# A change to a kernel

A Trainium2 kernel in raw Bass. Each change is traced through the code before it is run; then its result is given, and at the end why.

## The inputs

From the reference program:

~~~python
kernel_name = 'mk_cond_resid_d2_seqx_r4_56b5e0'
_drawn_inputs = setup_inputs
def setup_inputs(seed: int=0):
    np.random.seed(seed)
    _w = jnp.asarray
    def _rec_inputs():
        import jax
        import jax.numpy as jnp
        _rk = jax.random.key(seed)
        x = -0.000125 + 0.9999 * jax.random.normal(jax.random.fold_in(_rk, 1), (128, 64, 512), jnp.float32)
        _lenS = 64 - jax.random.randint(jax.random.fold_in(_rk, 7), (128,), 0, max(1, 64 // 4) + 1, jnp.int32)
        _lenS2 = 64 - jax.random.randint(jax.random.fold_in(_rk, 8), (128,), 0, max(1, 64 // 4) + 1, jnp.int32)
        cond_2048 = 0.000782532 + 0.100527 * jax.random.normal(jax.random.fold_in(_rk, 11), (128, 512), jnp.float32)
        return (x, cond_2048)
    x, cond_2048 = _rec_inputs()
    def _L0_cond_setup():
        import jax, jax.numpy as jnp
        import numpy as np
        key = jax.random.key(seed)
        k1, k2, k3 = jax.random.split(key, 3)
        B, L, D, K = (4, 1024, 512, 4)
        x = jax.random.normal(k1, (B, L, D), dtype=jnp.float32)
        w = jax.random.normal(k2, (K, 1, D), dtype=jnp.float32) * 0.1
        b = jax.random.normal(k3, (D,), dtype=jnp.float32) * 0.1
        return {'x': x, 'w': w, 'b': b}
    _L0_cond_all = _L0_cond_setup()
    _L0_cond_in = {k: v for k, v in _L0_cond_all.items() if k in ('b',)}
    del _L0_cond_all
    def _L1_cond_setup():
        import jax, jax.numpy as jnp
        import numpy as np
        B, T, D = (16, 128, 512)
        key = jax.random.key(seed)
        k0, k1, k2, k3 = jax.random.split(key, 4)
        scale = 1.0 / np.sqrt(D)
        return {'initial_state': jax.random.normal(k0, (B, D), jnp.float32), 'inputs': jax.random.normal(k1, (B, T, D), jnp.float32), 'W_ih': jax.random.normal(k2, (D, 3 * D), jnp.float32) * scale, 'W_hh': jax.random.normal(k3, (D, 3 * D), jnp.float32) * scale, 'b_ih': jnp.zeros((3 * D,), jnp.float32), 'b_hh': jnp.zeros((3 * D,), jnp.float32)}
    _L1_cond_all = _L1_cond_setup()
    _L1_cond_in = {k: v for k, v in _L1_cond_all.items() if k in ('W_ih', 'W_hh', 'b_ih', 'b_hh')}
    del _L1_cond_all
    return {'x': x, 'cond_2048': cond_2048, 'L0_cond_b': _L0_cond_in['b'], 'L1_cond_W_ih': _L1_cond_in['W_ih'], 'L1_cond_W_hh': _L1_cond_in['W_hh'], 'L1_cond_b_ih': _L1_cond_in['b_ih'], 'L1_cond_b_hh': _L1_cond_in['b_hh']}
def setup_inputs(seed=0):
    import zlib
    import numpy as np
    out = dict(_drawn_inputs(seed))
    spreads = {'L1_cond_b_ih': (0.0, 0.1), 'L1_cond_b_hh': (0.0, 0.272)}
    factors = {}
    for name, (base, spread) in spreads.items():
        noise = np.random.default_rng([zlib.crc32(name.encode()), seed]).standard_normal(out[name].shape)
        drawn = base * np.exp(spread * noise) if base else spread * noise
        out[name] = jnp.asarray(drawn.astype(out[name].dtype))
    for name, factor in factors.items():
        out[name] = (out[name] * factor).astype(out[name].dtype)
    return out
~~~

## The kernel

This version passes the check below.

~~~python
from contextlib import ExitStack
import concourse.bass as bass
from concourse import mybir
P = 128
F32 = mybir.dt.float32
F32R = mybir.dt.float32r
ALU = mybir.AluOpType
ACT = mybir.ActivationFunctionType
KW = 4
RING = 4
SLICE = 32
PIECE = 8
BANK = 512
def conv_residual_gru(
    nc: bass.Bass,
    x: bass.AP,
    taps: bass.AP,
    conv_b: bass.AP,
    w_ih: bass.AP,
    w_hh: bass.AP,
    b_ih: bass.AP,
    b_hh: bass.AP,
    out: bass.AP,
):
    B, T, D = x.shape
    K = taps.shape[0]
    NG = w_ih.shape[1]
    assert B == P and 2 * T == P and NG == 3 * D and D == 4 * P == BANK and K >= T and taps.shape[1] == D
    KB = D // P
    CH = D // (2 * P)
    GROUPS = P // SLICE
    PIECES = SLICE // PIECE
    NPIECE = CH * GROUPS * PIECES
    BPAIRS = BANK // P
    NBANK = CH * P // BPAIRS
    PBANKS = PIECE // BPAIRS
    STRIPS = P // SLICE
    def x_strip(k, q):
        c, g = k // 2, k % 2 * 2 + q // 2
        return c * 2 * P + q % 2 * P + g * SLICE
    R, Z, N = 0, D, 2 * D
    CHUNK_BANKS, GROUP_BANKS = NBANK // CH, NBANK // (CH * GROUPS)
    HALF_U = T // 2
    GCOLS = T * 2 * SLICE
    tap_rows = nc.dram_tensor("tap_rows", [2 * T, D], F32, kind="Internal").ap()
    xres = nc.dram_tensor("xres", [GROUPS, B, T, 2 * SLICE], F32, kind="Internal").ap()
    top = [2048]
    def place(name, cols, dtype=F32, parts=P):
        t = nc.alloc_sbuf_tensor_at(name, [parts, cols], dtype, offset=top[0])
        top[0] += cols * KW
        return t
    x0_at = top[0]
    x_sb = [place(f"x_sb{c}", B * P) for c in range(CH)]
    x1_at = x0_at + B * P * KW
    toep1_at = top[0]
    toep1 = place("toep1", T * P)
    diag_at = top[0]
    diag = [place(f"diag{n}", PIECE * P) for n in range(2)]
    conv_bias = place("conv_bias", D)
    ident = place("ident", P)
    h = place("h", D)
    toep0_at = top[0]
    toep0 = place("toep0", T * P)
    toep = [toep0, toep1]
    stage_at = top[0]
    stage_odd = place("stage_odd", GCOLS)
    assert top[0] <= nc.SBUF_PARTITION_SIZE_BYTES - 64
    top[0] = toep1_at + HALF_U * P * KW
    stage_even = place("stage_even", GCOLS)
    assert top[0] <= diag_at
    top[0] = x0_at
    kept = place("kept", GROUPS * GCOLS)
    assert top[0] <= x1_at
    top[0] = stage_at
    lag0 = place("lag0", D, parts=1)
    zeros = place("zeros", D, parts=T)
    top[0] = toep0_at
    raw = [place(f"w_{name}_raw", KB * NG) for name in ("ih", "hh")]
    assert top[0] <= stage_at + GCOLS * KW
    top[0] = x1_at
    hi, lo = [], []
    for name in ("ih", "hh"):
        hi.append(place(f"w_{name}_hi", KB * NG, F32R))
        lo.append(place(f"w_{name}_lo", KB * NG, F32R))
    assert top[0] <= diag_at
    top[0] = diag_at
    hT_hi, hT_lo, xT_hi, xT_lo = (place(n, D, F32R) for n in ("hT_hi", "hT_lo", "xT_hi", "xT_lo"))
    xt = [place("xt0", D)]
    assert top[0] <= diag_at + (2 * PIECE * P + D) * KW
    top[0] = toep0_at
    xt += [place(f"xt{n}", D) for n in range(1, RING)]
    out_t = [place(f"out_t{n}", D) for n in range(RING)]
    pre_r, pre_z, r, z, n_gate = (place(n, D) for n in ("pre_r", "pre_z", "r", "z", "n_gate"))
    new_h, new_x, reset_h, pre_n = (place(n, D) for n in ("new_h", "new_x", "reset_h", "pre_n"))
    h_less_n = place("h_less_n", D)
    bias_ih, bias_hh = place("bias_ih", NG), place("bias_hh", NG)
    assert top[0] <= stage_at + GCOLS * KW
    def stage(g):
        if g >= GROUPS:
            return kept[:, (g - GROUPS) * GCOLS:(g - GROUPS + 1) * GCOLS]
        return (stage_odd if g % 2 else stage_even)[:, :]
    ctx = ExitStack()
    with ctx:
        bank = [ctx.enter_context(nc.psum_tensor(f"bank{n}", [P, BANK], F32)) for n in range(8)]
        ps_r, ps_z, ps_in, ps_hn, ps_xT, ps_hT = bank[:6]
        def sem(name):
            return ctx.enter_context(nc.semaphore(name))
        lag0_loaded = sem("lag0_loaded")
        lag0_plus_one = sem("lag0_plus_one")
        zeros_set = sem("zeros_set")
        tap_rows_stored = sem("tap_rows_stored")
        x_loaded = [sem(f"x_loaded{c}") for c in range(CH)]
        toep_loaded = [sem(f"toep_loaded{c}") for c in range(CH)]
        bias_loaded = sem("bias_loaded")
        diag_zeroed = sem("diag_zeroed")
        ident_set = sem("ident_set")
        diag_ready = sem("diag_ready")
        conv_done = sem("conv_done")
        stage_ready = sem("stage_ready")
        xres_stored = [sem(f"xres_stored{n}") for n in ("_even", "_odd")]
        toep_zeroed = [sem(f"toep_zeroed{n}") for n in range(2)]
        raw_loaded = [sem(f"raw_loaded_{name}") for name in ("ih", "hh")]
        w_hi_ready = sem("w_hi_ready")
        w_lo_ready = sem("w_lo_ready")
        h0_loaded = sem("h0_loaded")
        gate_bias_loaded = sem("gate_bias_loaded")
        bias_rz_ready = sem("bias_rz_ready")
        xt_loaded = [sem(f"xt_loaded{n}") for n in range(RING)]
        xT_done = sem("xT_done")
        xT_hi_ready = sem("xT_hi_ready")
        xT_lo_ready = sem("xT_lo_ready")
        hT_done = sem("hT_done")
        hT_hi_ready = sem("hT_hi_ready")
        hT_lo_ready = sem("hT_lo_ready")
        gi_done = sem("gi_done")
        gh_r_done = sem("gh_r_done")
        gh_n_done = sem("gh_n_done")
        gh_z_done = sem("gh_z_done")
        new_x_ready = sem("new_x_ready")
        pre_r_ready = sem("pre_r_ready")
        r_ready = sem("r_ready")
        new_h_ready = sem("new_h_ready")
        reset_h_ready = sem("reset_h_ready")
        pre_n_ready = sem("pre_n_ready")
        n_ready = sem("n_ready")
        h_less_n_ready = sem("h_less_n_ready")
        pre_z_ready = sem("pre_z_ready")
        z_ready = sem("z_ready")
        z_part_ready = sem("z_part_ready")
        h_ready = sem("h_ready")
        out_ready = sem("out_ready")
        out_stored = [sem(f"out_stored{n}") for n in range(RING)]
        ROUNDS = T // RING
        assert T % RING == 0 and ROUNDS >= 3
        def rounds(eng, first, body):
            if first:
                for u in range(RING):
                    body(0, u)
            with eng.Fori(1 if first else 0, ROUNDS - 1) as i:
                for u in range(RING):
                    body(i, u)
            for u in range(RING):
                body(ROUNDS - 1, u)
        def last(i, u):
            return not isinstance(i, bass.RuntimeValue) and i == ROUNDS - 1 and u == RING - 1
        def thirds(k):
            return [slice(c, c + D) for c in range(k * NG, (k + 1) * NG, D)]
        block = ctx.enter_context(nc.Block())
        def load_toeplitz(eng, c, part):
            for half in range(2):
                ch = (2 * c + half) * P
                rows = T - part * HALF_U
                src = tap_rows[part * HALF_U:, ch:ch + P]
                src = bass.AP(src.tensor, src.offset, [[D, rows], [D, HALF_U], [1, P]])
                cols = slice(part * HALF_U * P, (part + 1) * HALF_U * P)
                eng.dma_start(toep[c][half * T:half * T + rows, cols].rearrange("s (u i) -> s u i", i=P),
                              src).then_inc(toep_loaded[c], 16)
        def zero_toeplitz(eng, c, half):
            eng.memset(toep[c][half * T + HALF_U:(half + 1) * T, HALF_U * P:T * P], 0.0).then_inc(toep_zeroed[half], 1)
        @block.sync
        def _(sp):
            def load_x(c, b0, b1):
                for half in range(2):
                    ch = (2 * c + half) * P
                    sp.dma_start(
                        x_sb[c][half * T:(half + 1) * T, b0 * P:b1 * P].rearrange("s (b i) -> s b i", i=P),
                        x[b0:b1, :, ch:ch + P].rearrange("b s i -> s b i"),
                    ).then_inc(x_loaded[c], 16)
            def store_group(g):
                sp.wait_ge(stage_ready, (g + 1) * GROUP_BANKS)
                sp.dma_start(xres[g].rearrange("b u e -> b (u e)"), stage(g)).then_inc(xres_stored[g % 2], 16)
            load_x(0, 0, B)
            sp.wait_ge(toep_loaded[0], 64)
            load_x(1, 0, B // 2)
            store_group(0)
            load_x(1, B // 2, B)
            store_group(1)
            load_toeplitz(sp, 1, 0)
            store_group(2)
            sp.wait_ge(xres_stored[0], 32)
            load_toeplitz(sp, 1, 1)
            store_group(3)
            sp.wait_ge(diag_ready, NPIECE // CH)
            sp.wait_ge(xres_stored[1], 32)
            for which, w in enumerate((w_ih, w_hh)):
                for k in range(KB):
                    for q in range(STRIPS):
                        row = k * P + q * SLICE if which else x_strip(k, q)
                        sp.dma_start(raw[which][q * SLICE:(q + 1) * SLICE, k * NG:(k + 1) * NG],
                                     w[row:row + SLICE, :]).then_inc(raw_loaded[which], 16)
            def load_xt(u, back):
                sp.dma_start(
                    xt[u][:, 0:D // 2].rearrange("b (g o e) -> b g o e", g=GROUPS, o=1),
                    xres[:, :, bass.ds(back, 1), :].rearrange("g b o e -> b g o e"),
                ).then_inc(xt_loaded[u], 16)
                sp.dma_start(
                    xt[u][:, D // 2:D].rearrange("b (g e) -> b g e", g=GROUPS),
                    kept[:, :].rearrange("b (g u e) -> b g (u e)", g=GROUPS, u=T)[
                        :, :, bass.ds(back * (2 * SLICE), 2 * SLICE)],
                ).then_inc(xt_loaded[u], 16)
            sp.wait_ge(stage_ready, NBANK)
            load_xt(0, T - 1)
            sp.wait_ge(w_lo_ready, 2 * KB)
            for b, bias in ((b_ih, bias_ih), (b_hh, bias_hh)):
                sp.dma_start(bias[:, :], b.partition_broadcast(P)).then_inc(gate_bias_loaded, 16)
            for t in range(1, RING):
                load_xt(t, T - 1 - t)
            def step(i, u):
                sp.wait_ge(out_ready, i * RING + u + 1)
                t = i * RING + u
                sp.dma_start(out[:, bass.ds(t, 1), :].rearrange("b o d -> b (o d)"),
                             out_t[u][:, :]).then_inc(out_stored[u], 16)
                if isinstance(i, bass.RuntimeValue) or i < ROUNDS - 1:
                    load_xt(u, T - 1 - RING - u - i * RING)
            rounds(sp, False, step)
            for u in range(RING):
                sp.wait_ge(out_stored[u], 16 * ROUNDS)
        @block.gpsimd
        def _(pool):
            nc.gpsimd.memset(zeros[:, :], 0.0).then_inc(zeros_set, 1)
            for n in range(2):
                nc.gpsimd.memset(diag[n][:, :], 0.0).then_inc(diag_zeroed, 1)
            nc.gpsimd.memset(ident[:, :], 0.0).then_inc(ident_set, 1)
            pool.wait_ge(ident_set, 1)
            nc.gpsimd.affine_select(out=ident[:, :], in_=ident[:, :], compare_op=ALU.not_equal, fill=1.0,
                                    base=0, pattern=[[-1, P]], channel_multiplier=1).then_inc(ident_set, 1)
            pool.wait_ge(ident_set, 2)
            zero_toeplitz(nc.gpsimd, 0, 0)
            pool.wait_ge(toep_zeroed[0], 1)
            pool.wait_ge(xres_stored[0], 32)
            zero_toeplitz(nc.gpsimd, 1, 0)
        @block.scalar
        def _(act):
            act.dma_start(lag0[:, :], taps[K - 1:K, :]).then_inc(lag0_loaded, 16)
            act.dma_start(conv_bias[:, :], conv_b.partition_broadcast(P)).then_inc(bias_loaded, 16)
            act.dma_start(tap_rows[0:T - 1, :], taps[K - T:K - 1, :]).then_inc(tap_rows_stored, 16)
            act.dma_start(h[:, :], taps).then_inc(h0_loaded, 16)
            act.wait_ge(zeros_set, 1)
            act.dma_start(tap_rows[T:2 * T, :], zeros[:, :]).then_inc(tap_rows_stored, 16)
            act.wait_ge(lag0_plus_one, 1)
            act.dma_start(tap_rows[T - 1:T, :], lag0[:, :]).then_inc(tap_rows_stored, 16)
            act.wait_ge(tap_rows_stored, 48)
            for part in range(2):
                load_toeplitz(act, 0, part)
            act.wait_ge(diag_zeroed, 2)
            for p in range(NPIECE):
                c, i0 = p // (NPIECE // CH), p % (NPIECE // CH) * PIECE
                if i0 == 0:
                    act.wait_ge(toep_loaded[c], 64)
                    for half in range(2):
                        act.wait_ge(toep_zeroed[half], c + 1)
                if p >= 2:
                    act.wait_ge(conv_done, (p - 1) * PBANKS)
                for half in range(2):
                    rows = slice(half * T, (half + 1) * T)
                    m = nc.scalar.activation(
                        diag[p % 2][rows, :].rearrange("s (i h u) -> s i h u", i=PIECE, h=2)[:, :, half, :],
                        toep[c][rows, :].rearrange("s (u i) -> s i u", u=T)[:, i0:i0 + PIECE, :], ACT.Copy)
                m.then_inc(diag_ready, 1)
            act.wait_ge(conv_done, NBANK)
            for which in range(2):
                act.wait_ge(raw_loaded[which], 16 * KB * STRIPS)
                for k in range(KB):
                    for cols in thirds(k):
                        m = nc.scalar.activation(hi[which][:, cols], raw[which][:, cols], ACT.Copy)
                        m.then_inc(w_hi_ready, 1)
                if which == 0:
                    act.wait_ge(hT_done, 1)
                    nc.scalar.activation(hT_hi[:, :], ps_hT[:, :], ACT.Copy).then_inc(hT_hi_ready, 1)
                    act.wait_ge(xT_done, 1)
                    nc.scalar.activation(xT_hi[:, :], ps_xT[:, :], ACT.Copy).then_inc(xT_hi_ready, 1)
            def step(i, u):
                t = i * RING + u
                act.wait_ge(pre_r_ready, t + 1)
                nc.scalar.activation(r[:, :], pre_r[:, :], ACT.Sigmoid).then_inc(r_ready, 1)
                if not last(i, u):
                    act.wait_ge(xT_done, t + 2)
                    nc.scalar.activation(xT_hi[:, :], ps_xT[:, :], ACT.Copy).then_inc(xT_hi_ready, 1)
                act.wait_ge(pre_n_ready, t + 1)
                nc.scalar.activation(n_gate[:, :], pre_n[:, :], ACT.Tanh).then_inc(n_ready, 1)
                act.wait_ge(pre_z_ready, t + 1)
                nc.scalar.activation(z[:, :], pre_z[:, :], ACT.Sigmoid).then_inc(z_ready, 1)
                if not last(i, u):
                    act.wait_ge(hT_done, t + 2)
                    nc.scalar.activation(hT_hi[:, :], ps_hT[:, :], ACT.Copy).then_inc(hT_hi_ready, 1)
            rounds(act, False, step)
        @block.vector
        def _(dve):
            dve.wait_ge(lag0_loaded, 16)
            nc.vector.tensor_scalar_add(lag0[:, :], lag0[:, :], 1.0).then_inc(lag0_plus_one, 1)
            dve.wait_ge(bias_loaded, 16)
            zero_toeplitz(nc.vector, 0, 1)
            def low_part(lo_out, psum, hi_in, hi_ready, lo_ready, count):
                dve.wait_ge(hi_ready, count)
                nc.vector.tensor_tensor(lo_out[:, :], psum[:, :], hi_in[:, :].bitcast(F32),
                                        ALU.subtract).then_inc(lo_ready, 1)
            for m in range(NBANK):
                g, i0 = m // GROUP_BANKS, m % GROUP_BANKS * BPAIRS
                c = g // GROUPS
                if m == CHUNK_BANKS:
                    dve.wait_ge(xres_stored[0], 32)
                    zero_toeplitz(nc.vector, 1, 1)
                dve.wait_ge(conv_done, m + 1)
                if i0 == 0 and g == 1:
                    dve.wait_ge(tap_rows_stored, 48)
                elif i0 == 0 and g in (2, 3):
                    dve.wait_ge(xres_stored[g % 2], 16)
                i1 = (g % GROUPS) * SLICE + i0
                bias = conv_bias[:, c * 2 * P:(c + 1) * 2 * P].rearrange("b (h i) -> b i h", h=2)
                nc.vector.tensor_tensor(
                    stage(g).rearrange("b (u h i) -> b i h u", h=2, i=SLICE)[:, i0:i0 + BPAIRS],
                    bank[m % 8][:, :].rearrange("b (i h u) -> b i h u", i=BPAIRS, h=2),
                    bias[:, i1:i1 + BPAIRS, :].unsqueeze(3).to_broadcast([P, BPAIRS, 2, T]),
                    ALU.add,
                ).then_inc(stage_ready, 1)
            for which in range(2):
                for k in range(KB):
                    for n, cols in enumerate(thirds(k)):
                        dve.wait_ge(w_hi_ready, (which * KB + k) * 3 + n + 1)
                        m = nc.vector.tensor_tensor(lo[which][:, cols], raw[which][:, cols],
                                                    hi[which][:, cols].bitcast(F32), ALU.subtract)
                    m.then_inc(w_lo_ready, 1)
                if which == 0:
                    low_part(hT_lo, ps_hT, hT_hi, hT_hi_ready, hT_lo_ready, 1)
                    low_part(xT_lo, ps_xT, xT_hi, xT_hi_ready, xT_lo_ready, 1)
            dve.wait_ge(gate_bias_loaded, 32)
            nc.vector.tensor_tensor(bias_ih[:, 0:N], bias_ih[:, 0:N], bias_hh[:, 0:N],
                                    ALU.add).then_inc(bias_rz_ready, 1)
            dve.wait_ge(bias_rz_ready, 1)
            def step(i, u):
                t = i * RING + u
                dve.wait_ge(gi_done, t + 1)
                nc.vector.tensor_tensor(new_x[:, :], ps_in[:, :], bias_ih[:, N:NG], ALU.add).then_inc(new_x_ready, 1)
                dve.wait_ge(gh_r_done, t + 1)
                nc.vector.tensor_tensor(pre_r[:, :], ps_r[:, :], bias_ih[:, R:R + D], ALU.add).then_inc(pre_r_ready, 1)
                if not last(i, u):
                    low_part(xT_lo, ps_xT, xT_hi, xT_hi_ready, xT_lo_ready, t + 2)
                dve.wait_ge(gh_n_done, t + 1)
                nc.vector.tensor_tensor(new_h[:, :], ps_hn[:, :], bias_hh[:, N:NG], ALU.add).then_inc(new_h_ready, 1)
                dve.wait_ge(new_h_ready, t + 1)
                dve.wait_ge(r_ready, t + 1)
                nc.vector.tensor_tensor(reset_h[:, :], new_h[:, :], r[:, :], ALU.mult).then_inc(reset_h_ready, 1)
                dve.wait_ge(reset_h_ready, t + 1)
                nc.vector.tensor_tensor(pre_n[:, :], reset_h[:, :], new_x[:, :], ALU.add).then_inc(pre_n_ready, 1)
                dve.wait_ge(n_ready, t + 1)
                nc.vector.tensor_tensor(h_less_n[:, :], h[:, :], n_gate[:, :],
                                        ALU.subtract).then_inc(h_less_n_ready, 1)
                dve.wait_ge(gh_z_done, t + 1)
                nc.vector.tensor_tensor(pre_z[:, :], ps_z[:, :], bias_ih[:, Z:Z + D], ALU.add).then_inc(pre_z_ready, 1)
                dve.wait_ge(h_less_n_ready, t + 1)
                dve.wait_ge(z_ready, t + 1)
                nc.vector.tensor_tensor(h_less_n[:, :], z[:, :], h_less_n[:, :], ALU.mult).then_inc(z_part_ready, 1)
                dve.wait_ge(z_part_ready, t + 1)
                nc.vector.tensor_tensor(h[:, :], n_gate[:, :], h_less_n[:, :], ALU.add).then_inc(h_ready, 1)
                dve.wait_ge(h_ready, t + 1)
                if isinstance(i, bass.RuntimeValue) or i > 0:
                    dve.wait_ge(out_stored[u], 16 * i)
                for c in range(CH):
                    m = nc.vector.tensor_tensor(
                        out_t[u][:, c * 2 * P:(c + 1) * 2 * P].rearrange("b (h g i) -> b h g i", h=2, g=GROUPS),
                        xt[u][:, c * 2 * P:(c + 1) * 2 * P].rearrange("b (g h i) -> b h g i", h=2, g=GROUPS),
                        h[:, c * 2 * P:(c + 1) * 2 * P].rearrange("b (h g i) -> b h g i", h=2, g=GROUPS),
                        ALU.add)
                m.then_inc(out_ready, 1)
                if not last(i, u):
                    low_part(hT_lo, ps_hT, hT_hi, hT_hi_ready, hT_lo_ready, t + 2)
            dve.wait_ge(h0_loaded, 16)
            rounds(dve, True, step)
        @block.tensor
        def _(pe):
            for p in range(NPIECE):
                c, i0 = p // (NPIECE // CH), p % (NPIECE // CH) * PIECE
                if i0 == 0:
                    pe.wait_ge(x_loaded[c], 64 if c else 32)
                pe.wait_ge(diag_ready, p + 1)
                for j in range(PIECE):
                    m = (p * PIECE + j) // BPAIRS
                    if j % BPAIRS == 0 and m >= 8:
                        pe.wait_ge(stage_ready, m - 7)
                    mm = nc.tensor.matmul(
                        bank[m % 8][:, j % BPAIRS * P:(j % BPAIRS + 1) * P],
                        x_sb[c][:, :].rearrange("s (b i) -> s i b", b=B)[:, i0 + j, :],
                        diag[p % 2][:, j * P:(j + 1) * P], start=True, stop=True)
                    if j % BPAIRS == BPAIRS - 1:
                        mm.then_inc(conv_done, 1)
            def transpose(psum, done, block_of):
                for k in range(KB):
                    mm = nc.tensor.transpose(psum[:, k * P:(k + 1) * P], block_of(k), ident[:, :])
                mm.then_inc(done, 1)
            def h_block(k):
                return h[:, k * P:(k + 1) * P]
            def x_block(u):
                return lambda k: xt[u][:, k * P:(k + 1) * P]
            def product(psum, part_hi, part_lo, which, gate, start, stop):
                for k in range(KB):
                    rows = slice(k * P, (k + 1) * P)
                    cols = slice(k * NG + gate, k * NG + gate + D)
                    for n, (a, w) in enumerate(((part_hi, hi), (part_hi, lo), (part_lo, hi))):
                        mm = nc.tensor.matmul(psum[:, :], a[:, rows], w[which][:, cols],
                                              start=start and k == 0 and n == 0,
                                              stop=stop and k == KB - 1 and n == 2)
                return mm
            def x_product(psum, gate, stop):
                return product(psum, xT_hi, xT_lo, 0, gate, True, stop)
            def h_product(psum, gate, start):
                return product(psum, hT_hi, hT_lo, 1, gate, start, True)
            pe.wait_ge(ident_set, 2)
            pe.wait_ge(h0_loaded, 16)
            pe.wait_ge(stage_ready, NBANK)
            transpose(ps_hT, hT_done, h_block)
            pe.wait_ge(xt_loaded[0], 32)
            transpose(ps_xT, xT_done, x_block(0))
            pe.wait_ge(w_lo_ready, KB)
            pe.wait_ge(xT_lo_ready, 1)
            x_product(ps_r, R, False)
            x_product(ps_in, N, True)
            x_product(ps_z, Z, False).then_inc(gi_done, 1)
            pe.wait_ge(w_lo_ready, 2 * KB)
            def step(i, u):
                t = i * RING + u
                pe.wait_ge(hT_lo_ready, t + 1)
                h_product(ps_r, R, False).then_inc(gh_r_done, 1)
                if not last(i, u):
                    nxt = (u + 1) % RING
                    pe.wait_ge(xt_loaded[nxt], 32 * (i + (u + 1) // RING) + 32)
                    transpose(ps_xT, xT_done, x_block(nxt))
                h_product(ps_hn, N, True).then_inc(gh_n_done, 1)
                h_product(ps_z, Z, False).then_inc(gh_z_done, 1)
                if not last(i, u):
                    pe.wait_ge(xT_lo_ready, t + 2)
                    pe.wait_ge(pre_r_ready, t + 1)
                    x_product(ps_r, R, False)
                    pe.wait_ge(new_x_ready, t + 1)
                    x_product(ps_in, N, True)
                    pe.wait_ge(h_ready, t + 1)
                    transpose(ps_hT, hT_done, h_block)
                    pe.wait_ge(pre_z_ready, t + 1)
                    x_product(ps_z, Z, False).then_inc(gi_done, 1)
            rounds(pe, False, step)
_INS = ["x", "cond_2048", "L0_cond_b", "L1_cond_W_ih", "L1_cond_W_hh", "L1_cond_b_ih", "L1_cond_b_hh"]
_OUTS = [((128, 64, 512), "float32")]
def kernel(**inputs):
    import numpy as _np
    import concourse.bacc as _bacc
    from concourse import mybir as _mybir
    from concourse.bass_utils import run_bass_kernel_spmd as _run
    nc = _bacc.Bacc("TRN2", target_bir_lowering=False, num_devices=1, dynamic_dma_scratch_size=1024)
    arrays, args = {}, []
    for name in _INS:
        a = _np.ascontiguousarray(inputs[name])
        arrays[f"in_{name}_dram"] = a
        args.append(nc.dram_tensor(f"in_{name}_dram", a.shape, _mybir.dt.from_np(a.dtype), kind="ExternalInput").ap())
    for i, (shape, dtype) in enumerate(_OUTS):
        dt = _mybir.dt.from_np(_np.dtype(dtype))
        args.append(nc.dram_tensor(f"out_{i}_dram", shape, dt, kind="ExternalOutput").ap())
    conv_residual_gru(nc, *args)
    r = _run(nc, [arrays], core_ids=[0])
    return r.results[0]["out_0_dram"]
~~~

## The check

Each version is built for the chip and then run in the instruction-level simulator with its race detector on. The run must end, and the outputs must be finite and agree with the reference within bounds. A version can fail by a data race, a semaphore race, a deadlock, NaN or inf, wrong values, a read of memory that it has not written, or a refusal by the build. The simulator fills memory that was never written with NaN and refuses most reads of bytes that still belong to an earlier tile. The race detector takes semaphore waits and drains, with what follows from them, as order. Queue order serves between TensorE's matmuls and transposes, except in the row-tile case below; on another engine it does not order a compute instruction's write after an earlier compute instruction's read, whatever the distance. It also counts as data races, when nothing orders them, two engines on one PSUM bank and 32-partition quadrant, reads included; two matmuls from different row tiles of one tiling mode into one bank and quadrant; and two Pool instructions in which different Q7 cores both read or both write the same 16 partitions, the cores being counted from each operand's start partition. A wait on an engine's compute instruction covers its earlier compute instructions. Most reads of SBUF or PSUM bytes last written under another tensor's name are refused, padding included.

## Change 1, to the kernel above

~~~diff
--- before.py
+++ after.py
@@ -42,7 +42,6 @@
     CHUNK_BANKS, GROUP_BANKS = NBANK // CH, NBANK // (CH * GROUPS)
     HALF_U = T // 2
     GCOLS = T * 2 * SLICE
-    tap_rows = nc.dram_tensor("tap_rows", [2 * T, D], F32, kind="Internal").ap()
     xres = nc.dram_tensor("xres", [GROUPS, B, T, 2 * SLICE], F32, kind="Internal").ap()
     top = [2048]
     def place(name, cols, dtype=F32, parts=P):
@@ -53,15 +52,20 @@
     x_sb = [place(f"x_sb{c}", B * P) for c in range(CH)]
     x1_at = x0_at + B * P * KW
     toep1_at = top[0]
-    toep1 = place("toep1", T * P)
+    top[0] += T * P * KW
     diag_at = top[0]
     diag = [place(f"diag{n}", PIECE * P) for n in range(2)]
     conv_bias = place("conv_bias", D)
-    ident = place("ident", P)
-    h = place("h", D)
+    ident = place("ident", P + T)
+    window = place("window", P + T, F32R)
+    in_matrix = place("in_matrix", T)
+    taps_at = top[0]
+    taps_hi, taps_lo = (place(n, CH * P, F32R) for n in ("taps_hi", "taps_lo"))
     toep0_at = top[0]
-    toep0 = place("toep0", T * P)
-    toep = [toep0, toep1]
+    top[0] = toep1_at
+    toep_span = place("toep_span", (toep0_at - toep1_at) // KW + T * P)
+    to_toep0 = (toep0_at - toep1_at) // KW
+    toep = [toep_span[:, to_toep0:to_toep0 + T * P], toep_span[:, 0:T * P]]
     stage_at = top[0]
     stage_odd = place("stage_odd", GCOLS)
     assert top[0] <= nc.SBUF_PARTITION_SIZE_BYTES - 64
@@ -72,8 +76,12 @@
     kept = place("kept", GROUPS * GCOLS)
     assert top[0] <= x1_at
     top[0] = stage_at
-    lag0 = place("lag0", D, parts=1)
-    zeros = place("zeros", D, parts=T)
+    taps_sb = place("taps_sb", CH * P)
+    taps_plus = place("taps_plus", CH * P)
+    lag0_row = place("lag0_row", 1)
+    top[0] = taps_at
+    h = place("h", D)
+    assert top[0] <= toep0_at
     top[0] = toep0_at
     raw = [place(f"w_{name}_raw", KB * NG) for name in ("ih", "hh")]
     assert top[0] <= stage_at + GCOLS * KW
@@ -105,12 +113,17 @@
         ps_r, ps_z, ps_in, ps_hn, ps_xT, ps_hT = bank[:6]
         def sem(name):
             return ctx.enter_context(nc.semaphore(name))
-        lag0_loaded = sem("lag0_loaded")
-        lag0_plus_one = sem("lag0_plus_one")
-        zeros_set = sem("zeros_set")
-        tap_rows_stored = sem("tap_rows_stored")
+        taps_loaded = sem("taps_loaded")
+        lag0_row_set = sem("lag0_row_set")
+        taps_plus_ready = sem("taps_plus_ready")
+        taps_hi_ready = sem("taps_hi_ready")
+        taps_lo_ready = sem("taps_lo_ready")
+        window_ready = sem("window_ready")
+        in_matrix_set = sem("in_matrix_set")
         x_loaded = [sem(f"x_loaded{c}") for c in range(CH)]
-        toep_loaded = [sem(f"toep_loaded{c}") for c in range(CH)]
+        shift_done = sem("shift_done")
+        toep_even_ready = sem("toep_even_ready")
+        toep_odd_ready = sem("toep_odd_ready")
         bias_loaded = sem("bias_loaded")
         diag_zeroed = sem("diag_zeroed")
         ident_set = sem("ident_set")
@@ -118,7 +131,6 @@
         conv_done = sem("conv_done")
         stage_ready = sem("stage_ready")
         xres_stored = [sem(f"xres_stored{n}") for n in ("_even", "_odd")]
-        toep_zeroed = [sem(f"toep_zeroed{n}") for n in range(2)]
         raw_loaded = [sem(f"raw_loaded_{name}") for name in ("ih", "hh")]
         w_hi_ready = sem("w_hi_ready")
         w_lo_ready = sem("w_lo_ready")
@@ -166,17 +178,18 @@
         def thirds(k):
             return [slice(c, c + D) for c in range(k * NG, (k + 1) * NG, D)]
         block = ctx.enter_context(nc.Block())
-        def load_toeplitz(eng, c, part):
-            for half in range(2):
-                ch = (2 * c + half) * P
-                rows = T - part * HALF_U
-                src = tap_rows[part * HALF_U:, ch:ch + P]
-                src = bass.AP(src.tensor, src.offset, [[D, rows], [D, HALF_U], [1, P]])
-                cols = slice(part * HALF_U * P, (part + 1) * HALF_U * P)
-                eng.dma_start(toep[c][half * T:half * T + rows, cols].rearrange("s (u i) -> s u i", i=P),
-                              src).then_inc(toep_loaded[c], 16)
-        def zero_toeplitz(eng, c, half):
-            eng.memset(toep[c][half * T + HALF_U:(half + 1) * T, HALF_U * P:T * P], 0.0).then_inc(toep_zeroed[half], 1)
+        def shifts(late):
+            return [(T + n if late else u, u) for n, u in enumerate(range(HALF_U if late else 0, T))]
+        def to_toeplitz(copy, late, u):
+            b = bank[u % 8]
+            mask = in_matrix[:, u:u + 1]
+            if late:
+                return copy(toep[1][:, u * P:(u + 1) * P], b[:, 0:P], mask)
+            if u >= HALF_U:
+                return copy(toep[0][:, u * P:(u + 1) * P], b[:, P:2 * P], mask)
+            both = toep_span[:, u * P:(u + 1) * P]
+            both = bass.AP(both.tensor, both.offset, [both.ap[0], [to_toep0, CH], [1, P]])
+            return copy(both, b[:, 0:CH * P].rearrange("p (c i) -> p c i", c=CH), mask)
         @block.sync
         def _(sp):
             def load_x(c, b0, b1):
@@ -189,16 +202,17 @@
             def store_group(g):
                 sp.wait_ge(stage_ready, (g + 1) * GROUP_BANKS)
                 sp.dma_start(xres[g].rearrange("b u e -> b (u e)"), stage(g)).then_inc(xres_stored[g % 2], 16)
+            for c in range(CH):
+                for half in range(2):
+                    ch = (2 * c + half) * P
+                    sp.dma_start(taps_sb[half * T:(half + 1) * T, (1 - c) * P:(2 - c) * P],
+                                 taps[K - T:K, ch:ch + P]).then_inc(taps_loaded, 16)
             load_x(0, 0, B)
-            sp.wait_ge(toep_loaded[0], 64)
             load_x(1, 0, B // 2)
             store_group(0)
+            store_group(1)
+            store_group(2)
             load_x(1, B // 2, B)
-            store_group(1)
-            load_toeplitz(sp, 1, 0)
-            store_group(2)
-            sp.wait_ge(xres_stored[0], 32)
-            load_toeplitz(sp, 1, 1)
             store_group(3)
             sp.wait_ge(diag_ready, NPIECE // CH)
             sp.wait_ge(xres_stored[1], 32)
@@ -218,6 +232,8 @@
                     kept[:, :].rearrange("b (g u e) -> b g (u e)", g=GROUPS, u=T)[
                         :, :, bass.ds(back * (2 * SLICE), 2 * SLICE)],
                 ).then_inc(xt_loaded[u], 16)
+            sp.wait_ge(shift_done, T + HALF_U)
+            sp.dma_start(h[:, :], taps).then_inc(h0_loaded, 16)
             sp.wait_ge(stage_ready, NBANK)
             load_xt(0, T - 1)
             sp.wait_ge(w_lo_ready, 2 * KB)
@@ -237,45 +253,54 @@
                 sp.wait_ge(out_stored[u], 16 * ROUNDS)
         @block.gpsimd
         def _(pool):
-            nc.gpsimd.memset(zeros[:, :], 0.0).then_inc(zeros_set, 1)
+            def ones_where(out, base, pattern):
+                return nc.gpsimd.affine_select(out=out, in_=out, compare_op=ALU.not_equal, fill=1.0, base=base,
+                                               pattern=pattern, channel_multiplier=1)
+            nc.gpsimd.memset(lag0_row[:, :], 0.0).then_inc(lag0_row_set, 1)
+            for n in range(2):
+                pool.wait_ge(lag0_row_set, n + 1)
+                ones_where(lag0_row[:, :], 1 - (n + 1) * T, [[0, 1]]).then_inc(lag0_row_set, 1)
+            nc.gpsimd.memset(ident[:, :], 0.0).then_inc(ident_set, 1)
+            pool.wait_ge(ident_set, 1)
+            ones_where(ident[:, :], 0, [[-1, P + T]]).then_inc(ident_set, 1)
+            nc.gpsimd.memset(in_matrix[:, :], 1.0).then_inc(in_matrix_set, 1)
+            pool.wait_ge(in_matrix_set, 1)
+            nc.gpsimd.affine_select(out=in_matrix[0:T, :], in_=in_matrix[0:T, :], compare_op=ALU.is_ge, fill=0.0,
+                                    base=T - 1, pattern=[[-1, T]], channel_multiplier=-1).then_inc(in_matrix_set, 1)
+            pool.wait_ge(in_matrix_set, 2)
             for n in range(2):
                 nc.gpsimd.memset(diag[n][:, :], 0.0).then_inc(diag_zeroed, 1)
-            nc.gpsimd.memset(ident[:, :], 0.0).then_inc(ident_set, 1)
-            pool.wait_ge(ident_set, 1)
-            nc.gpsimd.affine_select(out=ident[:, :], in_=ident[:, :], compare_op=ALU.not_equal, fill=1.0,
-                                    base=0, pattern=[[-1, P]], channel_multiplier=1).then_inc(ident_set, 1)
-            pool.wait_ge(ident_set, 2)
-            zero_toeplitz(nc.gpsimd, 0, 0)
-            pool.wait_ge(toep_zeroed[0], 1)
-            pool.wait_ge(xres_stored[0], 32)
-            zero_toeplitz(nc.gpsimd, 1, 0)
         @block.scalar
         def _(act):
-            act.dma_start(lag0[:, :], taps[K - 1:K, :]).then_inc(lag0_loaded, 16)
             act.dma_start(conv_bias[:, :], conv_b.partition_broadcast(P)).then_inc(bias_loaded, 16)
-            act.dma_start(tap_rows[0:T - 1, :], taps[K - T:K - 1, :]).then_inc(tap_rows_stored, 16)
-            act.dma_start(h[:, :], taps).then_inc(h0_loaded, 16)
-            act.wait_ge(zeros_set, 1)
-            act.dma_start(tap_rows[T:2 * T, :], zeros[:, :]).then_inc(tap_rows_stored, 16)
-            act.wait_ge(lag0_plus_one, 1)
-            act.dma_start(tap_rows[T - 1:T, :], lag0[:, :]).then_inc(tap_rows_stored, 16)
-            act.wait_ge(tap_rows_stored, 48)
-            for part in range(2):
-                load_toeplitz(act, 0, part)
+            act.wait_ge(ident_set, 2)
+            nc.scalar.activation(window[:, :], ident[:, :], ACT.Copy).then_inc(window_ready, 1)
+            act.wait_ge(taps_plus_ready, 1)
+            nc.scalar.activation(taps_hi[:, :], taps_plus[:, :], ACT.Copy).then_inc(taps_hi_ready, 1)
+            act.wait_ge(in_matrix_set, 2)
+            def shifted(late):
+                for n, u in shifts(late):
+                    if u % 2 == 0:
+                        act.wait_ge(shift_done, n + 1)
+                        to_toeplitz(lambda o, i, m: nc.scalar.activation(o, i, ACT.Identity, scale=m),
+                                    late, u).then_inc(toep_even_ready, 1)
+            shifted(False)
             act.wait_ge(diag_zeroed, 2)
             for p in range(NPIECE):
                 c, i0 = p // (NPIECE // CH), p % (NPIECE // CH) * PIECE
+                if p == NPIECE // CH:
+                    act.wait_ge(xres_stored[0], 32)
+                    shifted(True)
                 if i0 == 0:
-                    act.wait_ge(toep_loaded[c], 64)
-                    for half in range(2):
-                        act.wait_ge(toep_zeroed[half], c + 1)
+                    act.wait_ge(toep_even_ready, (T + c * HALF_U) // 2)
+                    act.wait_ge(toep_odd_ready, (T + c * HALF_U) // 2)
                 if p >= 2:
                     act.wait_ge(conv_done, (p - 1) * PBANKS)
                 for half in range(2):
                     rows = slice(half * T, (half + 1) * T)
                     m = nc.scalar.activation(
                         diag[p % 2][rows, :].rearrange("s (i h u) -> s i h u", i=PIECE, h=2)[:, :, half, :],
-                        toep[c][rows, :].rearrange("s (u i) -> s i u", u=T)[:, i0:i0 + PIECE, :], ACT.Copy)
+                        toep[c][rows].rearrange("s (u i) -> s i u", u=T)[:, i0:i0 + PIECE, :], ACT.Copy)
                 m.then_inc(diag_ready, 1)
             act.wait_ge(conv_done, NBANK)
             for which in range(2):
@@ -306,10 +331,22 @@
             rounds(act, False, step)
         @block.vector
         def _(dve):
-            dve.wait_ge(lag0_loaded, 16)
-            nc.vector.tensor_scalar_add(lag0[:, :], lag0[:, :], 1.0).then_inc(lag0_plus_one, 1)
+            dve.wait_ge(taps_loaded, 16 * 2 * CH)
+            dve.wait_ge(lag0_row_set, 3)
+            nc.vector.tensor_scalar(taps_plus[:, :], taps_sb[:, :], lag0_row[:, 0:1], None,
+                                    ALU.add).then_inc(taps_plus_ready, 1)
+            dve.wait_ge(taps_hi_ready, 1)
+            nc.vector.tensor_tensor(taps_lo[:, :], taps_plus[:, :], taps_hi[:, :].bitcast(F32),
+                                    ALU.subtract).then_inc(taps_lo_ready, 1)
+            dve.wait_ge(in_matrix_set, 2)
+            def shifted(late):
+                for n, u in shifts(late):
+                    if u % 2:
+                        dve.wait_ge(shift_done, n + 1)
+                        to_toeplitz(lambda o, i, m: nc.vector.tensor_scalar(o, i, m, None, ALU.mult),
+                                    late, u).then_inc(toep_odd_ready, 1)
+            shifted(False)
             dve.wait_ge(bias_loaded, 16)
-            zero_toeplitz(nc.vector, 0, 1)
             def low_part(lo_out, psum, hi_in, hi_ready, lo_ready, count):
                 dve.wait_ge(hi_ready, count)
                 nc.vector.tensor_tensor(lo_out[:, :], psum[:, :], hi_in[:, :].bitcast(F32),
@@ -319,11 +356,9 @@
                 c = g // GROUPS
                 if m == CHUNK_BANKS:
                     dve.wait_ge(xres_stored[0], 32)
-                    zero_toeplitz(nc.vector, 1, 1)
+                    shifted(True)
                 dve.wait_ge(conv_done, m + 1)
-                if i0 == 0 and g == 1:
-                    dve.wait_ge(tap_rows_stored, 48)
-                elif i0 == 0 and g in (2, 3):
+                if i0 == 0 and g in (2, 3):
                     dve.wait_ge(xres_stored[g % 2], 16)
                 i1 = (g % GROUPS) * SLICE + i0
                 bias = conv_bias[:, c * 2 * P:(c + 1) * 2 * P].rearrange("b (h i) -> b i h", h=2)
@@ -388,8 +423,30 @@
             rounds(dve, True, step)
         @block.tensor
         def _(pe):
+            pe.wait_ge(window_ready, 1)
+            pe.wait_ge(taps_lo_ready, 1)
+            def shift(late):
+                for n, u in shifts(late):
+                    if late:
+                        if n == T:
+                            pe.wait_ge(stage_ready, CHUNK_BANKS)
+                        used = n - 8 if n >= T + 8 else 0
+                    else:
+                        used = n - 8
+                    if used >= 0 and n >= 8 and not (late and n < T + 8):
+                        ready = toep_odd_ready if u % 2 else toep_even_ready
+                        pe.wait_ge(ready, used // 2 + 1)
+                    for part in (taps_hi, taps_lo):
+                        mm = nc.tensor.matmul(bank[u % 8][:, 0:CH * P], window[:, u:u + P], part[:, :],
+                                              start=part is taps_hi, stop=part is taps_lo)
+                    mm.then_inc(shift_done, 1)
+            shift(False)
+            pe.wait_ge(toep_even_ready, T // 2)
+            pe.wait_ge(toep_odd_ready, T // 2)
             for p in range(NPIECE):
                 c, i0 = p // (NPIECE // CH), p % (NPIECE // CH) * PIECE
+                if p == NPIECE // CH:
+                    shift(True)
                 if i0 == 0:
                     pe.wait_ge(x_loaded[c], 64 if c else 32)
                 pe.wait_ge(diag_ready, p + 1)
@@ -405,20 +462,23 @@
                         mm.then_inc(conv_done, 1)
             def transpose(psum, done, block_of):
                 for k in range(KB):
-                    mm = nc.tensor.transpose(psum[:, k * P:(k + 1) * P], block_of(k), ident[:, :])
+                    mm = nc.tensor.transpose(psum[:, k * P:(k + 1) * P], block_of(k), ident[:, 0:P])
                 mm.then_inc(done, 1)
             def h_block(k):
                 return h[:, k * P:(k + 1) * P]
             def x_block(u):
                 return lambda k: xt[u][:, k * P:(k + 1) * P]
+            def block_product(psum, part_hi, part_lo, which, gate, k, start, stop):
+                rows = slice(k * P, (k + 1) * P)
+                cols = slice(k * NG + gate, k * NG + gate + D)
+                for n, (a, w) in enumerate(((part_hi, hi), (part_hi, lo), (part_lo, hi))):
+                    mm = nc.tensor.matmul(psum[:, :], a[:, rows], w[which][:, cols],
+                                          start=start and n == 0, stop=stop and n == 2)
+                return mm
             def product(psum, part_hi, part_lo, which, gate, start, stop):
                 for k in range(KB):
-                    rows = slice(k * P, (k + 1) * P)
-                    cols = slice(k * NG + gate, k * NG + gate + D)
-                    for n, (a, w) in enumerate(((part_hi, hi), (part_hi, lo), (part_lo, hi))):
-                        mm = nc.tensor.matmul(psum[:, :], a[:, rows], w[which][:, cols],
-                                              start=start and k == 0 and n == 0,
-                                              stop=stop and k == KB - 1 and n == 2)
+                    mm = block_product(psum, part_hi, part_lo, which, gate, k,
+                                       start and k == 0, stop and k == KB - 1)
                 return mm
             def x_product(psum, gate, stop):
                 return product(psum, xT_hi, xT_lo, 0, gate, True, stop)
@@ -430,11 +490,12 @@
             transpose(ps_hT, hT_done, h_block)
             pe.wait_ge(xt_loaded[0], 32)
             transpose(ps_xT, xT_done, x_block(0))
-            pe.wait_ge(w_lo_ready, KB)
             pe.wait_ge(xT_lo_ready, 1)
-            x_product(ps_r, R, False)
-            x_product(ps_in, N, True)
-            x_product(ps_z, Z, False).then_inc(gi_done, 1)
+            for k in range(KB):
+                pe.wait_ge(w_lo_ready, k + 1)
+                for psum, gate, stop in ((ps_r, R, False), (ps_z, Z, False), (ps_in, N, True)):
+                    mm = block_product(psum, xT_hi, xT_lo, 0, gate, k, k == 0, stop and k == KB - 1)
+            mm.then_inc(gi_done, 1)
             pe.wait_ge(w_lo_ready, 2 * KB)
             def step(i, u):
                 t = i * RING + u
~~~

### Trace

1. Diff in order.
- `tap_rows` in DRAM is dropped.
- The layout gains a 192-column `ident`, `window`, `in_matrix`, `taps_hi`, `taps_lo`, and one `toep_span` that holds both Toeplitz matrices.
- `taps_sb`, `taps_plus` and `lag0_row` lie on `stage_odd`; `h` lies on `taps_hi`/`taps_lo`.
- The semaphores change to `taps_*`, `lag0_row_set`, `window_ready`, `in_matrix_set`, `shift_done` and `toep_even/odd_ready`.
- `shifts`/`to_toeplitz` replace the load and zero helpers.
- SP loads the taps, reorders its stores, and loads `h` late.
- Pool builds the masks. ACT and DVE copy shifted blocks out of PSUM.
- PE gains `shift`, and the first x products interleave over k.

2. Space, in bytes. `x_sb0` is at 2048, `x_sb1` at 67584, toep1 at 133120, `diag` at 165888, `conv_bias` at 174080, `ident` at 176128 (768), `window` at 176896 (768), `in_matrix` at 177664 (256), taps at 177920 (2048). toep0 is at 179968 and `stage_odd` at 212736, ending at 229120. With 224 KiB the assert's limit is 229376 − 64 = 229312, so 192 bytes remain. `h` ends at 179968, equal to `toep0_at`. `raw` ends at 179968 + 49152 = 229120, the asserted bound exactly. hi/lo end at 67584 + 98304 = 165888, which is `diag_at`. The xt/out/gate group takes 34816 + 12288 = 47104, within 49152. All the asserts hold.

3. Does the shift give the old matrix? `taps_sb[half*T+s, (1-c)*P+i]` is `taps[K-T+s, ch+i]`, so columns 0:128 hold c=1 and 128:256 hold c=0. `lag0_row` is 1 where p−63=0 and where p−127=0. The added 1 therefore lands on the lag 0 row of both halves. The product `window[:, u:u+P]` gives output row m = part[m+u], and zero when m+u≥128. The highest column is 63+127=190, below 192. In half 0, rows with s+u≥64 would pick up half 1 rows. `in_matrix` keeps 63−s−u≥0 on partitions 0:64 and is 1 above, so those rows become 0. The values match the old `tap_rows[s+u]` with its zero part.

4. Are the destinations right? `late` writes toep1 from `b[:, 0:P]` (c=1). For u≥32 early, toep0 takes `b[:, P:2*P]`. For u<32 the hand-built AP has steps `[to_toep0, CH], [1, P]` with `to_toep0` = 46848/4 = 11712. Index 0 is toep1 from columns 0:128 and index 1 is toep0 from 128:256. The step stays inside the 19904-element row and below the 16-bit bound. The partitions come from dim 0 alone, as the Trainium skill's SBUF page demands.

5. Operands. Both matmul operands are F32R and come from rounding writes (`window` by Copy, `taps_hi` by Copy, `taps_lo` by subtract). The output is 256 fp32, half a bank. The hi matmul starts, the lo matmul accumulates, with nothing between them in that bank. ACT uses `Identity` with a `[P,1]` fp32 scale, DVE `tensor_scalar` with a `[P,1]` scalar. PSUM is read by ACT and DVE only. Splitting the taps into hi and lo keeps precision near fp32, and the ones are exact.

6. Start-up order. Pool raises `lag0_row_set` to 1, 2, 3, each select waiting for its predecessor. DVE waits for 3 and for `taps_loaded` 64 = four DMAs of 16. ACT waits `ident_set` 2, then `taps_plus_ready`. DVE waits `taps_hi_ready` and raises `taps_lo_ready`. PE waits `window_ready` and `taps_lo_ready`. Every wait points backward, with no cycle.

7. Early PSUM reuse. For n=8, u=8, bank 0: `used`=0, so PE waits `toep_even_ready` ≥1, the copy of u=0. For n=9 it waits odd ≥1, the copy of u=1. For n=37, bank 5: odd ≥ 29//2+1=15, and the 15th odd is u=29. For n=63: odd ≥28, u=55. Even banks are read only by ACT and odd only by DVE, so the two never share a bank. Before conv, PE waits for 32 and 32.

8. Late shift. At p=16 PE waits `stage_ready` ≥32, so all conv banks are drained. The values n=64..71 need no further wait. n=72 (u=40) waits even ≥33, which is u=32, the first late even. n=73 waits odd ≥33, u=33. n=95 waits odd ≥ 87//2+1=44, the copy of n=87, u=55. The readers use `shift_done` ≥ n+1, from 65 to 96.

9. Could conv m=32 write bank 0 while ACT still reads shift u=56? `stage_ready` ≥25 is no help there. PE also waits `diag_ready` ≥17, and ACT issues that diagonal after `toep_even_ready` and `toep_odd_ready` ≥48, so every late copy has completed.

10. toep1's upper half shares bytes with `stage_even` (149504..165888). ACT and DVE both wait `xres_stored[0]` ≥32 (stores 0 and 2) before late copies. Groups 4 to 7 go to `kept`. u=32..63 on 128 partitions rewrites every byte under `toep_span` before the chunk 1 diagonal reads.

11. Deadlock at the chunk boundary? SP does stores 0, 1, 2, the second x half, then store 3. Group 2 needs store 0 and group 3 needs store 1, both already issued. PE's wait for 32 needs DVE through m=31, which needs conv through p=15 only. ACT's wait for store 2 needs `stage_ready` 24. All are reachable. The waits for 16 on `xres_stored` cannot be met by the later store, because that store needs the staging behind the wait.

12. `stage_odd` over `taps_sb`, `taps_plus`, `lag0_row`: DVE's own earlier reads need more than queue order. Group 1 waits `conv_done` ≥9, which follows PE's wait on `taps_lo_ready`, and that covers both DVE reads; ACT's read is covered by `taps_hi_ready`. Closed despite the removed `tap_rows_stored` wait.

13. `h` over the split taps: SP waits `shift_done` ≥ 96, the last matmul reading them; DVE's read of `taps_hi` precedes `taps_lo_ready`, which PE awaited. PE and DVE still wait `h0_loaded` 16. `raw` over toep0 waits `diag_ready` 16, after all chunk 0 reads by ACT and, through the 32-count waits, all DVE writes. hi over toep1 waits `conv_done` 64, which follows the last diagonal.

14. Interleaved x products: r, z, in have banks 0, 1, 2; each starts only at k=0, n=0. `w_lo_ready` k+1 covers block k, and `xT_lo_ready` already follows all four. `gi_done` on the final `ps_in` matmul covers the earlier ones. z is later accumulated by `h_product(..., False)` as before.

15. Forecast: the riskiest new access is the conv write into a bank that a late copy still reads, and `act.wait_ge(toep_even_ready, ...)` with its odd twin before `diag_ready` 17 closes it. The tight SBUF total and the two-block AP are the residual risks. No fault stands, so a pass is expected.

Verdict before the run: it passes the check (chance of passing: 87 in 100).

### Result

The version passed the check.

## Why change 1 passed

A near version was refused by the build:

~~~text
AssertionError: matmul output free dimension mismatch: expected 192 (rhs free dimension), but got 128
  line 537, in kernel: conv_residual_gru(nc, *args)
  line 424, in conv_residual_gru: @block.tensor
  line 490, in _: transpose(ps_hT, hT_done, h_block)
  line 465, in transpose: mm = nc.tensor.transpose(psum[:, k * P:(k + 1) * P], block_of(k), ident[:, :])
~~~

From that version to this one:

~~~diff
--- before.py
+++ after.py
@@ -203,9 +203,9 @@
                 sp.wait_ge(stage_ready, (g + 1) * GROUP_BANKS)
                 sp.dma_start(xres[g].rearrange("b u e -> b (u e)"), stage(g)).then_inc(xres_stored[g % 2], 16)
-            for half in range(2):
-                sp.dma_start(
-                    taps_sb[half * T:(half + 1) * T, :].rearrange("r (c i) -> r c i", c=CH),
-                    taps[K - T:K, :].rearrange("r (c h i) -> r c h i", c=CH, h=2)[:, :, half, :],
-                ).then_inc(taps_loaded, 16)
+            for c in range(CH):
+                for half in range(2):
+                    ch = (2 * c + half) * P
+                    sp.dma_start(taps_sb[half * T:(half + 1) * T, (1 - c) * P:(2 - c) * P],
+                                 taps[K - T:K, ch:ch + P]).then_inc(taps_loaded, 16)
             load_x(0, 0, B)
             load_x(1, 0, B // 2)
@@ -332,5 +332,5 @@
         @block.vector
         def _(dve):
-            dve.wait_ge(taps_loaded, 32)
+            dve.wait_ge(taps_loaded, 16 * 2 * CH)
             dve.wait_ge(lag0_row_set, 3)
             nc.vector.tensor_scalar(taps_plus[:, :], taps_sb[:, :], lag0_row[:, 0:1], None,
@@ -463,5 +463,5 @@
             def transpose(psum, done, block_of):
                 for k in range(KB):
-                    mm = nc.tensor.transpose(psum[:, k * P:(k + 1) * P], block_of(k), ident[:, :])
+                    mm = nc.tensor.transpose(psum[:, k * P:(k + 1) * P], block_of(k), ident[:, 0:P])
                 mm.then_inc(done, 1)
             def h_block(k):
~~~

The change widens `ident` from `P` to `P + T` columns, 128 to 192, so that `window` can be copied from it. The most easily missed consequence is in an old user, `transpose`. It writes 128 columns, `psum[:, k * P:(k + 1) * P]`, and the identity is its `rhs`.

The near version still passed `ident[:, :]`. The build refused the first call, `transpose(ps_hT, hT_done, h_block)`, with "expected 192 (rhs free dimension), but got 128". The printed version passes `ident[:, 0:P]`, so both widths are 128. That slice is the true identity, since `ones_where(ident[:, :], 0, [[-1, P + T]])` puts ones only where column equals partition. The rule comes from the message: outside DoubleRow, a matmul output's free size must equal that of its `rhs`. The Trainium skill's TensorE page agrees in describing a transpose as a matmul with the data and the identity as operands.

The new ordering also holds. Late copies reach toep1's upper half only after `xres_stored[0]` reaches 32, and `diag_ready` 17 follows 48 even and 48 odd copies before conv reuses the banks.

On a chip. No chip run of this version is shown, and a pass in the simulator leaves that open.

The trace in hindsight. The forecast was right. Steps 7 to 10 carried it: the bank parity, the counts 33 to 48 and the `diag_ready` gate recount correctly. Step 5 checked the shift operands but never the transpose whose identity grew to 192 columns, the one place the near run shows breaking. The pass settles the residual doubts of step 15: the 192 bytes of SBUF left under the assert's limit were enough, and the two-block access pattern built and gave accepted values. No step rested on left-out lines.

To carry over. When a change widens a shared constant tile for a new use, check every older whole-tile use of it, above all matmul and transpose operands whose free size must match the output.
